# A change to a kernel

A Trainium2 kernel in raw Bass. Each change is traced through the code before it is run; then its result is given, and at the end why.

## The inputs

From the reference program:

~~~python
kernel_name = 'mk_flamingo_gated_d1_seqx_r4_4e4fe0'
~~~

The reference program's inputs, by name, type and shape:

~~~text
x: float32 [2, 1024, 256]
ctx_768: float32 [2, 64, 192]
g_xattn: float32 [1]
g_ffn: float32 [1]
L0_xattn_g_x: float32 [256]
L0_xattn_b_x: float32 [256]
L0_xattn_g_c: float32 [192]
L0_xattn_b_c: float32 [192]
L0_xattn_Wq: float32 [256, 1024]
L0_xattn_Wk: float32 [192, 1024]
L0_xattn_Wv: float32 [192, 1024]
L0_xattn_Wo: float32 [1024, 256]
L0_ffn_router_w: float32 [256, 8]
L0_ffn_router_b: float32 [8]
L0_ffn_w1: float32 [8, 256, 512]
L0_ffn_b1: float32 [8, 512]
L0_ffn_w2: float32 [8, 512, 256]
L0_ffn_b2: float32 [8, 256]
L0_ffn_sw1: float32 [2, 256, 512]
L0_ffn_sb1: float32 [2, 512]
L0_ffn_sw2: float32 [2, 512, 256]
L0_ffn_sb2: float32 [2, 256]
~~~

## The kernel

This version passes the check below. Parts that the changes do not touch are left out, as marked.

~~~python
import numpy as np
import concourse.bass as bass
from concourse import mybir
from contextlib import ExitStack
F32 = mybir.dt.float32
F32R = mybir.dt.float32r
I32 = mybir.dt.int32
U32 = mybir.dt.uint32
ALU = mybir.AluOpType
ACT = mybir.ActivationFunctionType
AX = mybir.AxisListType
P = 128
BATCH, SEQ, D = 2, 1024, 256
TOK = BATCH * SEQ
NT = TOK // P
TPB = SEQ // P
KD = D // P
# ... lines 18 to 21 left out
E, S, HID = 8, 2, 512
HC = HID // P
SHC = S * HC
TOPK = 2
SLOT_TILES = TOK * TOPK // P + E - 1
SLOTS = SLOT_TILES * P
SUB = 256
TPS = SUB // P
NSUB = TOK // SUB
EARLY = 6
PAIRS = SHC // 2
# ... lines 33 to 37 left out
GROUPS = ((0, 4), (4, 8), (8, NT))
RANK_TILES = NT // 2
RANKED = (slice(0, RANK_TILES), slice(RANK_TILES, NT))
LEAD = 4
# ... lines 42 to 47 left out
def build(nc, x, ctx, g_xattn, g_ffn, g_x, b_x, g_c, b_c, Wq, Wk, Wv, Wo,
          router_w, router_b, w1, b1, w2, b2, sw1, sb1, sw2, sb2, out):
    st = ExitStack()
    with st:
        def sb(name, shape, dt=F32):
            return st.enter_context(nc.sbuf_tensor(name, shape, dt))
        def sem(name):
            return st.enter_context(nc.semaphore(name))
        psum = st.enter_context(nc.psum_tensor("psum", [P, 8 * BANK], F32))
        bank = [psum[:, i * BANK:(i + 1) * BANK] for i in range(8)]
# ... lines 58 to 60 left out
        HT_WORDS, W_WORDS, SW_WORDS = SHC * SUB, E * HC * D, S * KD * HID
        AT_X = 0
        AT_COLS = AT_X + NT * D
        AT_Y = AT_COLS + 2 * KD * SUB
        AT_YT = AT_Y + 2 * KC * INNER
        AT_W = AT_YT + KD * TOK
        AT_SW = AT_W + 2 * W_WORDS
        AT_STEP = AT_SW + 4 * SW_WORDS
# ... lines 69 to 82 left out
        yT = at_words("yT", [P, NT, KD, P], AT_YT)
# ... lines 84 to 88 left out
        w2_raw = at_words("w2_raw", [P, E, HC, D], AT_W2)
        w2_s = split("w2", [P, E, HC, D], AT_W2_HI, AT_W2)
# ... lines 91 to 93 left out
        sw2_s = [v[:, SW_WORDS:].rearrange("p (m n) -> p m n", m=SHC) for v in sw_s]
# ... lines 95 to 98 left out
        def row_of(word, specs):
            got = []
            for name, shape, dt in specs:
                got.append(at_words(name, shape, word, dt))
                word += int(np.prod(shape[1:]))
                word = -(-word // 8) * 8
            return got, word
        (ctx_sb, cn, cnT, kbd, wqT), end = row_of(AT_W + 2 * A_WORDS, [
            ("ctx_sb", [P, CDIM], F32), ("cn", [P, CDIM], F32), ("cnT", [P, KC, P], F32),
            ("kbd", [P, NPAIR, BATCH, P], F32), ("wqT", [P, NPAIR, KD, P], F32)])
# ... lines 109 to 116 left out
        PADT, PADE = RANK_TILES // 2, E // 2
# ... lines 118 to 140 left out
        run_t, run_e = ((run_a0, run_a1), (run_b0, run_b1)), (run_e0, run_e1)
# ... lines 142 to 146 left out
        early = shared_buffers("early", AT_COLS, AT_STEP)
        SUB_WORDS = 2 * KD * SUB + 4 * SUB + 2 * HT_WORDS
        late = shared_buffers("late", AT_W + W_WORDS, AT_W + W_WORDS + 2 * KD * SUB)
        final = shared_buffers("final", AT_W + W_WORDS + SUB_WORDS, AT_W2)
# ... lines 151 to 160 stand in the diff
        sb1_col = vec_col[:, 0:SHC]
        gx_col, bx_col = (vec_col[:, SHC + i * KD:SHC + (i + 1) * KD] for i in range(2))
        gc_col, bc_col = (cvec_col[:, i * KC:(i + 1) * KC] for i in range(2))
        b1_col = vec_col[:, NVEC - E * HC:]
# ... lines 165 to 183 left out
        ld_ctx, ld_cvec, ld_k, ld_v, ld_o, ld_small, ld_gate, ld_b2 = (
            sem(n) for n in ("ld_ctx", "ld_cvec", "ld_k", "ld_v", "ld_o", "ld_small", "ld_gate", "ld_b2"))
        NX, NQ = 4, 2
        ld_q = [sem(f"ld_q{i}") for i in range(NQ)]
        ld_x = [sem(f"ld_x{i}") for i in range(NX)]
        ld_sw, ld_w1, ld_w2 = (sem(n) for n in ("ld_sw", "ld_w1", "ld_w2"))
        consts, consts_a, counters, zeros_ready, names_filled, rows_zeroed, b2_hi, b2_ready = (
            sem(n) for n in ("consts", "consts_a", "counters", "zeros_ready", "names_filled", "rows_zeroed", "b2_hi",
                             "b2_ready"))
        cst_ready, cmv_ready, cve_ready, crc_ready, cn_ready, cnt_psum, cnt_ready = (
            sem(n) for n in ("cst_ready", "cmv_ready", "cve_ready", "crc_ready", "cn_ready", "cnt_psum", "cnt_ready"))
        kv_zeroed, cvec_psum, cvec_ready, vec_psum, vec_ready, kv_psum, kv_ready, wqt_psum, wqt_ready = (
            sem(n) for n in ("kv_zeroed", "cvec_psum", "cvec_ready", "vec_psum", "vec_ready", "kv_psum", "kv_ready",
                             "wqt_psum", "wqt_ready"))
        wqt_act = sem("wqt_act")
        fold_psum, fold_hi, fold_lo, vw_psum, vw_hi, vw_lo = (
            sem(n) for n in ("fold_psum", "fold_hi", "fold_lo", "vw_psum", "vw_hi", "vw_lo"))
        st1_ready, mv1_ready, r1_step, r1_ready, tg_ready, htg_ready = (
            sem(n) for n in ("st1_ready", "mv1_ready", "r1_step", "r1_ready", "tg_ready", "htg_ready"))
        z_ready, zt_psum, xn_raw_ready, xn_hi_ready, xn_ready, s_psum, max_ready, sub_ready, exp_ready = (
            sem(n) for n in ("z_ready", "zt_psum", "xn_raw_ready", "xn_hi_ready", "xn_ready", "s_psum", "max_ready",
                             "sub_ready", "exp_ready"))
        half_ready, sum_ready, rcp_ready, p_ready, pt_psum, pt_hi_ready, pt_lo_ready, o_psum = (
            sem(n) for n in ("half_ready", "sum_ready", "rcp_ready", "p_ready", "pt_psum", "pt_hi_ready", "pt_lo_ready",
                             "o_psum"))
        x1_ready, st2_ready, mv2_ready, ve2_ready, r2_ready, y_ready = (
            sem(n) for n in ("x1_ready", "st2_ready", "mv2_ready", "ve2_ready", "r2_ready", "y_ready"))
# ... lines 211 to 221 stand in the diff
        names_ready, weights_kept, scattered = sem("names_ready"), sem("weights_kept"), sem("scattered")
        pair_summed, summed = sem("pair_summed"), sem("summed")
        table_loaded = [sem(f"table_loaded{i}") for i in range(IN_FLIGHT)]
        got = [sem(f"got{i}") for i in range(NT // GROUP_OUT)]
        xsl_loaded = [sem(f"xsl_loaded{i}") for i in range(2)]
        xt_psum, xt_hi, xt_lo, b1_ready, h_psum, h_ready, ht_psum, ht_raw, ht_hi, ht_lo, ye_psum, ye_ready = (
            sem(n) for n in ("xt_psum", "xt_hi", "xt_lo", "b1_ready", "h_psum", "h_ready", "ht_psum", "ht_raw", "ht_hi",
                             "ht_lo", "ye_psum", "ye_ready"))
        y_stored = [sem(f"y_stored{i}") for i in range(2)]
        bias_psum = sem("bias_psum")
        out_ready, out_stored = sem("out_ready"), sem("out_stored")
# ... lines 233 to 243 left out
        LOOP0, LOOP1 = LEAD, NT - LEAD
# ... lines 245 to 254 left out
        def attention(eng, step, before={}):
            for i in range(STEPS.start, LOOP0):
                if i in before:
                    before[i]()
                step(i, i % 2, lambda t: 0 <= t < NT, i)
            with eng.Fori(0, (LOOP1 - LOOP0) // TOGETHER) as j:
                for u in range(TOGETHER):
                    step(LOOP0 + u + j * TOGETHER, u % 2, lambda t: True, None)
            for i in range(LOOP1, STEPS.stop):
                if i in before:
                    before[i]()
                step(i, i % 2, lambda t: 0 <= t < NT, i)
        SW_PIECES = LOOP1 - LOOP0
        SW_PIECE = 2 * SW_WORDS // SW_PIECES
        SPLIT = 2
# ... lines 270 to 283 stand in the diff
        ROUTED1 = SLOT_TILES - 2
        UNROLL = 8
        assert (ROUTED1 - ROUTED0) % UNROLL == 0 and UNROLL % IN_FLIGHT == 0
# ... lines 287 to 291 left out
        def routed(eng, step, before={}):
# ... lines 293 to 311 left out
        def _(sp):
# ... lines 313 to 347 left out
            sp.wait_ge(pos_ready, TOPK * len(RANKED))
            sp.wait_ge(names_filled, 16)
            sp.dma_start(w2_raw[:, :, :, :], w2.rearrange("e (m p) n -> p e m n", p=P)).then_inc(ld_w2, 16)
# ... lines 351 to 378 left out
        def _(pool):
# ... lines 380 to 405 left out
            def twice_first(n_group):
                first, end = GROUPS[n_group]
                g, n = slice(first, end), n_group * 6
                pool.wait_ge(mv1_ready, end)
                nc.gpsimd.tensor_scalar(ve1[:, g], mv1[:, g, 1], EPS, None, ALU.add).then_inc(r1_step, 1)
# ... lines 411 to 414 left out
            def twice_last(n_group):
                first, end = GROUPS[n_group]
# ... lines 417 to 420 left out
                nc.gpsimd.tensor_scalar(rq[:, g], rq[:, g], EPS, None, ALU.add).then_inc(r1_step, 1)
# ... lines 422 to 425 left out
            def twice(n_group):
                twice_first(n_group)
                twice_last(n_group)
            def beside_last():
# ... lines 430 to 432 left out
            def step(i, par, has, fixed):
# ... lines 434 to 440 left out
                if has(i - 1):
                    pool.wait_ge(mv2_ready, i)
                    nc.gpsimd.tensor_tensor(ve2[:, q:q + 1], mv2[:, q, 1:2], eps_col[:, :], ALU.add).then_inc(ve2_ready, 1)
# ... lines 444 to 454 left out
                def split_columns():
                    if has(i + 3):
                        pool.wait_ge(xn_hi_ready, i + 4)
                        nc.gpsimd.tensor_tensor(xn_lo[:, q, :, :], xn_raw[:, q, :, :], xn_hi[:, q, :, :].bitcast(F32),
                                                ALU.subtract).then_inc(xn_ready, 1)
# ... lines 460 to 467 left out
                if fixed == -1:
                    twice_last(2)
                if fixed is None:
                    piece = bass.ds((i - LOOP0) * SW_PIECE, SW_PIECE)
# ... lines 472 to 478 stand in the diff
                                        cols_h[:, :, :, :].bitcast(F32), ALU.subtract).then_inc(cols_ready, 1)
            turns = [(n, k, t) for n in range(len(RANKED)) for k in range(TOPK) for t in range(NT)[RANKED[n]]]
            def name(first, end):
                for n, k, t in turns[first:end]:
                    pool.wait_ge(pos_ready, n * TOPK + k + 1)
                    if (n, k, t) == turns[0]:
                        pool.wait_ge(names_filled, 16)
                        pool.wait_ge(names_ready, 2 * TOPK)
# ... lines 487 to 506 stand in the diff
                    pool.wait_ge(xt_psum, s - 1)
                nc.gpsimd.indirect_dma_start(xsl[:, s % 2, :], None, y_rows,
                                             bass.IndirectOffsetOnAxis(ap=table[:, s, 0:1].bitcast(I32), axis=0)
                                             ).then_inc(xsl_loaded[s % 2], 16)
            def scatter(s):
                pool.wait_ge(ye_ready, s + 1)
                nc.gpsimd.indirect_dma_start(y_tok, bass.IndirectOffsetOnAxis(ap=table[:, s, 1:2].bitcast(I32), axis=0),
# ... lines 514 to 527 stand in the diff
                if s >= 3:
                    scatter(s - 3)
            for s in range(SLOT_TILES - 3, SLOT_TILES):
                scatter(s)
        @block.scalar
        def _(act):
# ... lines 534 to 589 left out
            def step(i, par, has, fixed):
# ... lines 591 to 633 left out
                if fixed is None:
                    act.wait_ge(ld_sw, 32)
                    piece = bass.ds((i - LOOP0) * SW_PIECE, SW_PIECE)
                    nc.scalar.activation(sw_s[0][:, piece], sw_raw[:, piece], ACT.Copy).then_inc(sw_hi_ready, 1)
            def columns(c, buffers):
                nc.scalar.activation(buffers[0][0][:, :, :, :], yT[:, bass.ds(c * TPS, TPS), :, :], ACT.Copy
                                     ).then_inc(cols_hi, 1)
            def w1_copy(e):
                if e == 0:
                    act.wait_ge(ld_w1, 16)
                nc.scalar.activation(w1_s[0][:, e, :, :], w1_raw[:, e, :, :], ACT.Copy).then_inc(w1_hi_ready, 1)
            W2_FREE = {1: 0, 2: 0, 3: 0, 4: 0, 5: 2, 6: 4, 7: 6, 0: 6}
            def w2_copy(e):
                if e == W2_SPLIT[0]:
                    act.wait_ge(ld_w2, 16)
# ... lines 649 to 658 stand in the diff
                        last = nc.scalar.activation(stage[:, j % 2, u, :], bank[2 + j][:, u * SUB:(u + 1) * SUB], ACT.Gelu,
                                                    bias=sb1_col[:, 2 * j + u:2 * j + u + 1])
# ... lines 661 to 668 stand in the diff
            def warm_gelu():
                nc.scalar.activation(warm[:, :], minus_half[:, 0:1], ACT.Gelu)
            def exponent(n):
                act.wait_ge(dif_ready, n + 1)
                nc.scalar.activation(ex[:, RANKED[n]], dif[:, RANKED[n]], ACT.Exp).then_inc(ex_ready, 1)
            def first_columns():
                act.wait_ge(yt_ready, TPS)
# ... lines 676 to 682 stand in the diff
            columns(1, early)
            exponent(1)
            warm_gelu()
            def copies(c):
                return ([lambda e=e: w1_copy(e) for e in W1_HI.get(c, ())]
# ... lines 688 to 696 stand in the diff
                nc.scalar.activation(xsT_hi[:, :, :], bank[par][:, 0:D].rearrange("p (k n) -> p k n", k=KD), ACT.Copy
                                     ).then_inc(xt_hi, 1)
            def output(s, par):
# ... lines 700 to 704 left out
            def step(s, par, u):
# ... lines 706 to 716 left out
                for m in range(HC):
                    last = nc.scalar.activation(hr[:, m, :], bank[4 + par][:, m * P:(m + 1) * P], ACT.Gelu,
                                                bias=b1_cur[:, par, m:m + 1])
# ... lines 720 to 726 stand in the diff
            columns(LAST, final)
            output(SLOT_TILES - 1, (SLOT_TILES - 1) % 2)
            shared(EARLY, late)
            shared(LAST, final)
        @block.tensor
        def _(pe):
# ... lines 733 to 768 left out
            def fold(half):
                for n in FOLD_HALVES[half]:
                    if n in WQ_DVE:
                        pe.wait_ge(wqt_ready, WQ_DVE.index(n) + 1)
                    if n in WQ_ACT:
                        pe.wait_ge(wqt_act, WQ_ACT.index(n) + 1)
# ... lines 775 to 807 left out
            def step(i, par, has, fixed):
# ... lines 809 to 892 left out
            def hidden(c, buffers, pairs=range(PAIRS)):
                (cols_h, cols_l), _, _ = buffers
                pe.wait_ge(cols_ready, c + 1)
                for j in pairs:
                    if not peeled(c) or c >= 1:
                        pe.wait_ge(sh_raw, (c - 1) * PAIRS + (j + 1))
                    for u in range(2):
                        s, hc = (2 * j + u) // HC, (2 * j + u) % HC
                        n = 0
                        for w_part, x_part in ((sw1_s[0], cols_h), (sw1_s[1], cols_h), (sw1_s[0], cols_l)):
                            for k in range(KD):
                                last = nc.tensor.matmul(bank[2 + j][:, u * SUB:(u + 1) * SUB],
                                                        w_part[:, s, k, hc * P:(hc + 1) * P], x_part[:, :, k, :],
                                                        start=(n == 0), stop=(n == 3 * KD - 1))
                                n += 1
                    last.then_inc(sh_psum, 1)
# ... lines 909 to 921 left out
            def project(c, buffers, with_bias=True, with_later=False, middle=None, acc=ACC, bias=None):
                _, _, (hT_h, hT_l) = buffers
                def products(j, h_part, w_parts, start=False, stop=False):
                    for t in range(TPS):
                        for m in (2 * j, 2 * j + 1):
                            for w_part in w_parts:
                                last = nc.tensor.matmul(bank[acc + t][:, 0:D], h_part[:, m, t * P:(t + 1) * P],
                                                        w_part[:, m, :],
                                                        start=start and m == 2 * j and w_part is w_parts[0],
# ... lines 931 to 944 stand in the diff
                            nc.tensor.matmul(bank[acc + t][:, 0:D], bias_w[:, slot, t * P:(t + 1) * P], bias_rows[:, :],
                                             start=False, stop=False)
                        if with_later:
                            later_biases(c)
# ... lines 949 to 954 stand in the diff
                fold(0)
                fold(1)
            COUNTS = RANK_TILES * E
            def count_choices(n, ahead, totals):
                pe.wait_ge(chosen_ready, n + 1)
                group = chosen[:, RANKED[n], :].rearrange("p t e -> p (t e)")
                nc.tensor.matmul(ahead, before[:, :], group, start=True, stop=True)
                nc.tensor.matmul(totals, ones[:, :], group, start=True, stop=True).then_inc(count_psum, 1)
# ... lines 963 to 974 stand in the diff
            project(1, early, with_bias=False)
            def shared_step(c, buffers, with_later=False, middle=None):
                hidden(c, buffers, HALVES[0])
                bias_columns(c, 2 if with_later else 1)
# ... lines 979 to 1003 left out
            def step(s, par, u):
# ... lines 1005 to 1015 left out
                if not peeled(s) or s + 1 < SLOT_TILES:
                    fetch(s + 1, u + 1)
# ... lines 1018 to 1025 stand in the diff
                if not peeled(s) or s >= 2:
                    pe.wait_ge(ht_raw, s - 1)
                for m in range(HC):
                    last = nc.tensor.transpose(bank[4 + par][:, m * P:(m + 1) * P], hs[:, m * P:(m + 1) * P], ident[:, :])
# ... lines 1030 to 1033 left out
            pe.wait_ge(w1_ready, E)
            pe.wait_ge(sh_raw, EARLY * PAIRS)
# ... lines 1036 to 1044 left out
            pe.wait_ge(sh_raw, LAST * PAIRS + TPS)
            project(LAST, final, acc=LAST_ACC, bias=(EARLY, 1))
        @block.vector
        def _(dve):
# ... lines 1049 to 1058 left out
            def rank_tables():
                for r in (*run_t[0], *run_t[1], *run_e):
                    nc.vector.memset(r[:, :, :] if len(r.shape) == 3 else r[:, :], 0.0).then_inc(tables_ready, 1)
                dve.wait_ge(counters, 4)
                nc.vector.tensor_copy(iota_e[:, :], iota_e_i[:, :]).then_inc(tables_ready, 1)
                nc.vector.tensor_copy(iota_tile[:, :], iota_tile_i[:, :]).then_inc(tables_ready, 1)
                nc.vector.tensor_copy(iota_slot[:, :], iota_slot_i[:, :]).then_inc(tables_ready, 1)
                dve.wait_ge(tables_ready, TABLES - 1)
                nc.vector.tensor_scalar(first_row[:, :], iota_e[:, :], float(TOK), None, ALU.mult).then_inc(tables_ready, 1)
# ... lines 1068 to 1083 left out
            def fold_rest(half):
                for n in FOLD_HALVES[half]:
# ... lines 1086 to 1089 left out
                    nc.vector.tensor_tensor(part[1], bank[FOLD_BANK + n % 4].rearrange("p (c b n) -> p c b n", c=2, b=BATCH),
                                            part[0].bitcast(F32), ALU.subtract).then_inc(fold_lo, 1)
# ... lines 1092 to 1095 left out
            def values_rest(pieces):
                for n in pieces:
# ... lines 1098 to 1100 left out
                    nc.vector.tensor_tensor(VW[1][:, b, c:c + 2, :], bank[VW_BANKS[n]].rearrange("p (c n) -> p c n", c=2),
                                            VW[0][:, b, c:c + 2, :].bitcast(F32), ALU.subtract).then_inc(vw_lo, 1)
            def small_things():
# ... lines 1104 to 1112 left out
            def step(i, par, has, fixed):
# ... lines 1114 to 1122 left out
                if has(i + 4):
# ... lines 1124 to 1130 left out
                    nc.vector.tensor_scalar(zbuf[:, par, :], xs_all[:, at(t), :].rearrange("p a d -> p (a d)"),
                                            mv1[:, at(t), 0:1].rearrange("p a d -> p (a d)"), r1[:, at(t)],
                                            ALU.subtract, ALU.mult).then_inc(z_ready, 1)
# ... lines 1134 to 1139 left out
                    nc.vector.bn_aggr(mv2[:, q, :], st2[:, q, :]).then_inc(mv2_ready, 1)
                if has(i):
                    dve.wait_ge(pt_psum, i * 2 + 2)
# ... lines 1143 to 1148 stand in the diff
                    alone()
                    dve.wait_ge(half_ready, i + 2)
                    nc.vector.tensor_reduce(sm[:, q, :], half_sum[:, :, :], AX.X, ALU.add).then_inc(sum_ready, 1)
# ... lines 1152 to 1169 left out
                if has(i - 2):
# ... lines 1171 to 1173 left out
                    nc.vector.tensor_tensor(lg[:, par, :], bank[0][:, 0:E], rb_bc[:, :], ALU.add).then_inc(l_ready, 1)
# ... lines 1175 to 1177 left out
                if has(i + 2):
# ... lines 1179 to 1181 left out
                    nc.vector.tensor_tensor(Eb[par][:, :, :], scores, mx[:, par, :].unsqueeze(2).broadcast_to([P, H, CTX]),
                                            ALU.subtract).then_inc(sub_ready, 1)
# ... lines 1184 to 1188 left out
            dve.wait_ge(r1_ready, 1)
            count = [0]
            def link(ins):
# ... lines 1192 to 1197 stand in the diff
                    dve.wait_ge(tables_ready, TABLES)
                dve.wait_ge(top_kept, 2 * (n + 1) * RANK_TILES)
                nc.vector.tensor_tensor(dif[:, g], val[:, g, 1], val[:, g, 0], ALU.subtract).then_inc(dif_ready, 1)
                for k in range(TOPK):
                    link(nc.vector.tensor_tensor(oh[:, k, g, :], iota_e[:, :].unsqueeze(1).broadcast_to([P, RANK_TILES, E]),
                                                 idx[:, g, k].unsqueeze(2).broadcast_to([P, RANK_TILES, E]), ALU.is_equal))
                nc.vector.tensor_tensor(chosen[:, g, :], oh[:, 0, g, :], oh[:, 1, g, :], ALU.add).then_inc(chosen_ready, 1)
            def weigh(n):
                g = RANKED[n]
                dve.wait_ge(ex_ready, n + 1)
                link(nc.vector.tensor_scalar(den[:, g], ex[:, g], 1.0, None, ALU.add))
                link(nc.vector.reciprocal(prob[:, 0, g], den[:, g]))
                link(nc.vector.tensor_tensor(prob[:, 1, g], ex[:, g], prob[:, 0, g], ALU.mult))
                if n == 0:
# ... lines 1212 to 1229 stand in the diff
                                                 runs[a][:, PADT - d:PADT + RANK_TILES - d, :], ALU.add))
                    a, d = 1 - a, 2 * d
                assert a == 1
                dve.wait_ge(rank_read, n + 1)
                link(nc.vector.tensor_tensor(place[:, g, :], place[:, g, :], runs[a][:, PADT:, :], ALU.add))
            def position(n, k):
                g = RANKED[n]
                link(nc.vector.tensor_tensor(picked[:, k, g, :], oh[:, k, g, :], place[:, g, :], ALU.mult))
# ... lines 1238 to 1262 stand in the diff
                        comb_cur[:, n, :, :].rearrange("p t (n e) -> p t n e", n=COPIES)[:, :, :, 0:BIAS_ROWS],
                        comb[:, bass.ds(b * TPS, TPS), :].unsqueeze(2).broadcast_to([P, TPS, COPIES, BIAS_ROWS]))
                last.then_inc(comb_ready, 1)
            def bias_split(c, steps=1):
# ... lines 1267 to 1271 left out
                nc.vector.tensor_tensor(part, src[GAP:2 * GAP], part.bitcast(F32), ALU.subtract).then_inc(cur_ready, 1)
            def add_shared(c, t, done):
                dve.wait_ge(acc_psum, c * TPS + (t + 1))
                row = xs_all[:, at(c * TPS + t), :].rearrange("p a d -> p (a d)")
                nc.vector.scalar_tensor_tensor(row, bank[6 + t][:, 0:D], half_tg[:, 0:1], row, ALU.mult, ALU.add
                                               ).then_inc(done, 1)
            def add_later(c):
                dve.wait_ge(bias_psum, c - DELAY + 1)
                for t in range(TPS):
# ... lines 1281 to 1294 stand in the diff
            link(nc.vector.tensor_reduce(tiles_e[:, :], full_tile[:, :, :], AX.X, ALU.add))
            link(nc.vector.tensor_copy(run_e[0][:, PADE:], tiles_e[:, :]))
            f, d = 0, 1
            while d < E:
                link(nc.vector.tensor_tensor(run_e[1 - f][:, PADE:], run_e[f][:, PADE:], run_e[f][:, PADE - d:PADE + E - d],
# ... lines 1300 to 1315 stand in the diff
            link(nc.vector.tensor_reduce(moved_f[:, :], moved[:, :, :], AX.X, ALU.add))
            link(nc.vector.tensor_tensor(moved_f[:, :], moved_f[:, :], iota_slot[:, :], ALU.add))
            nc.vector.tensor_copy(name_tile[:, :], moved_f[:, :]).then_inc(routed_all, 1)
            dve.wait_ge(routed_all, 1)
            for t in range(TPS):
                add_shared(1, t, acc_free)
# ... lines 1322 to 1337 stand in the diff
                    add_later(c)
            def rests(c):
                return ([lambda e=e: w1_rest(e) for e in W1_LO.get(c, ())]
                        + [lambda e=e: w2_rest(e) for e in W2_LO.get(c, ())])
            def add_step(c):
# ... lines 1343 to 1355 stand in the diff
            bias_weights(EARLY, LAST)
            def turned(s, par):
                dve.wait_ge(xt_hi, s + 1)
                nc.vector.tensor_tensor(xsT_lo[:, :, :], bank[par][:, 0:D].rearrange("p (k n) -> p k n", k=KD),
                                        xsT_hi[:, :, :].bitcast(F32), ALU.subtract).then_inc(xt_lo, 1)
# ... lines 1361 to 1364 left out
            def step(s, par, u):
                if not peeled(s) or s >= 2:
                    dve.wait_ge(ht_raw, s - 1)
                nc.vector.tensor_copy(b1_cur[:, par, :], b1_col[:, bass.ds(expert(u) * HC, HC)]).then_inc(b1_ready, 1)
                dve.wait_ge(h_psum, s + 1)
                nc.vector.tensor_copy(hs[:, :], bank[2 + par][:, :]).then_inc(h_ready, 1)
# ... lines 1371 to 1384 left out
            def add_got(n):
                g = GROUPS_OUT[n]
                dve.wait_ge(got[g], 16 * TOPK)
                nc.vector.tensor_tensor(y_got[0][:, group(g), :], y_got[0][:, group(g), :], y_got[1][:, group(g), :],
                                        ALU.add).then_inc(pair_summed, 1)
                dve.wait_ge(pair_summed, n + 1)
                nc.vector.tensor_tensor(xs_all[:, group(g), :], xs_all[:, group(g), :], y_got[0][:, group(g), :],
                                        ALU.add).then_inc(summed, 1)
            def add_last(c, acc):
                for t in range(TPS):
                    dve.wait_ge(acc_psum, c * TPS + (t + 1))
                    nc.vector.scalar_tensor_tensor(xs_all[:, c * TPS + t, :], bank[acc + t][:, 0:D], half_tg[:, 0:1],
                                                   xs_all[:, c * TPS + t, :], ALU.mult, ALU.add).then_inc(out_ready, 1)
# ... lines 1398 to 1424 left out
~~~

## The check

Each version is built for the chip and then run in the instruction-level simulator with its race detector on. The run must end, and the outputs must be finite and agree with the reference within bounds. A version can fail by a data race, a semaphore race, a deadlock, NaN or inf, wrong values, a read of memory that it has not written, or a refusal by the build. The simulator fills memory that was never written with NaN and refuses most reads of bytes that still belong to an earlier tile.

## Change 1, to the kernel above

~~~diff
--- before.py
+++ after.py
@@ -151,10 +151,12 @@
         y_got = [at_words(f"y_got{i}", [P, NT, D], AT_W + i * NT * D) for i in range(2)]
         assert 2 * NT * D <= W_WORDS and SUB_WORDS + 2 * KD * SUB <= W_WORDS
         assert 4 * SUB + 2 * HT_WORDS <= W_WORDS
-        (xsl, xsT_hi, xsT_lo, hs, hr, hr_hi, hr_lo, ysl), end = row_of(AT_STEP, [
-            ("xsl", [P, 2, D], F32), ("xsT_hi", [P, KD, P], F32R), ("xsT_lo", [P, KD, P], F32R),
-            ("hs", [P, HID], F32), ("hr", [P, HC, P], F32), ("hr_hi", [P, 2, HC, P], F32R),
-            ("hr_lo", [P, 2, HC, P], F32R), ("ysl", [P, 2, D], F32)])
+        (hs, hr, xsl, xsT_hi, xsT_lo, ysl, hr_hi, hr_lo), end = row_of(AT_STEP, [
+            ("hs", [P, HID], F32), ("hr", [P, HC, P], F32), ("xsl", [P, 2, D], F32),
+            ("xsT_hi", [P, KD, P], F32R), ("xsT_lo", [P, KD, P], F32R), ("ysl", [P, 2, D], F32),
+            ("hr_hi", [P, 2, HC, P], F32R), ("hr_lo", [P, 2, HC, P], F32R)])
+        PAIR_WORDS = 2 * SUB
+        assert 2 * D == PAIR_WORDS and 2 * KD * P == PAIR_WORDS and HID + HC * P == 4 * SUB
         assert end <= AT_W2
         ident = sb("ident", [P, P])
         vec_col, cvec_col = sb("vec_col", [P, NVEC]), sb("cvec_col", [CK, NCVEC])
@@ -211,11 +213,12 @@
         y_kept = [sem(f"y_kept{i}") for i in range(2)]
         yt_psum, yt_ready, l_psum, l_ready, val_ready, idx_ready, top_kept = (
             sem(n) for n in ("yt_psum", "yt_ready", "l_psum", "l_ready", "val_ready", "idx_ready", "top_kept"))
-        sw_hi_ready, sw_ready, w1_hi_ready, w1_ready, w2_hi_ready, w2_dve, w2_pool = (
-            sem(n) for n in ("sw_hi_ready", "sw_ready", "w1_hi_ready", "w1_ready", "w2_hi_ready", "w2_dve", "w2_pool"))
-        tables_ready, rank_read = sem("tables_ready"), sem("rank_read")
+        sw_hi_ready, sw_ready, w1_hi_ready, w1_ready, w2_hi_ready, w2_ready = (
+            sem(n) for n in ("sw_hi_ready", "sw_ready", "w1_hi_ready", "w1_ready", "w2_hi_ready", "w2_ready"))
+        tables_ready, rank_read, runs_ready = sem("tables_ready"), sem("rank_read"), sem("runs_ready")
         route, chosen_ready, count_psum, dif_ready, ex_ready, pos_ready, routed_all = (
             sem(n) for n in ("route", "chosen_ready", "count_psum", "dif_ready", "ex_ready", "pos_ready", "routed_all"))
+        first_pair_used = sem("first_pair_used")
         cols_hi, cols_ready, comb_ready, ct_psum, bias_hi, cur_ready, sh_psum, sh_raw, sh_hi, sh_lo, acc_psum, acc_free = (
             sem(n) for n in ("cols_hi", "cols_ready", "comb_ready", "ct_psum", "bias_hi", "cur_ready", "sh_psum", "sh_raw",
                              "sh_hi", "sh_lo", "acc_psum", "acc_free"))
@@ -270,14 +273,13 @@
         W1_HI = {1: (0, 1, 2), 2: (3, 4, 5), 3: (6, 7)}
         W2_HI = {3: (1,), 4: (2, 3, 4, 5), 5: (6, 7)}
         W1_LO = {2: (0, 1, 2), 3: (3, 4, 5), 4: (6, 7)}
-        W2_LO = {4: (1,), 5: (2, 3, 4)}
+        W2_LO = {4: (1, 2), 5: (3, 4, 5, 6)}
         W2_SPLIT = (1, 2, 3, 4, 5, 6, 7, 0)
-        W2_POOL, W2_DVE = (5, 6), (1, 2, 3, 4, 7, 0)
         LATER = (0, 1)
-        NAMED_FIRST = 3
-        NAMED_BESIDE = ((0, 1, 1, 1, 3), (1, 1, 1, 1, 0))
+        NAMED_FIRST, NAMED_PACE = 4, 2
         DELAY = 3
         HALVES = (range(0, PAIRS // 2), range(PAIRS // 2, PAIRS))
+        FIRST_PAIRS = (range(0, 1), range(1, 3), range(3, PAIRS))
         def turn_of(c):
             return c - len(LATER)
         ROUTED0 = 5
@@ -472,7 +474,7 @@
                     pool.wait_ge(sw_hi_ready, i - (LOOP0 - 1))
                     nc.gpsimd.tensor_tensor(sw_s[1][:, piece], sw_raw[:, piece], sw_s[0][:, piece].bitcast(F32),
                                             ALU.subtract).then_inc(sw_ready, 1)
-            (cols_h, cols_l), stage, (hT_h, hT_l) = early
+            cols_h, cols_l = early[0]
             def columns_rest(c):
                 pool.wait_ge(cols_hi, c + 1)
                 nc.gpsimd.tensor_tensor(cols_l[:, :, :, :], yT[:, c * TPS:(c + 1) * TPS, :, :],
@@ -487,20 +489,10 @@
                     pool.wait_ge(weights_kept, n + 1)
                     nc.gpsimd.indirect_dma_start(names, bass.IndirectOffsetOnAxis(ap=pos[:, k, t:t + 1], axis=0),
                                                  named[:, k, t, :], None).then_inc(scattered, 16)
-            attention(pool, step, {-2: lambda: twice(1), NT - 2: beside_last, NT: lambda: name(0, NAMED_FIRST)})
-            done = NAMED_FIRST
-            for c in LATER:
-                for j in range(PAIRS):
-                    pool.wait_ge(sh_hi, c * PAIRS + j + 1)
-                    pair = slice(2 * j, 2 * j + 2)
-                    nc.gpsimd.tensor_tensor(hT_l[:, pair, :], stage[:, j % 2, :, :], hT_h[:, pair, :].bitcast(F32),
-                                            ALU.subtract).then_inc(sh_lo, 1)
-                    name(done, done + NAMED_BESIDE[c][j])
-                    done += NAMED_BESIDE[c][j]
-                columns_rest(c + 1)
-                name(done, done + NAMED_BESIDE[c][PAIRS])
-                done += NAMED_BESIDE[c][PAIRS]
-            name(done, len(turns))
+            attention(pool, step, {-2: lambda: twice(1), NT - 3: beside_last, NT: lambda: name(0, NAMED_FIRST)})
+            for n in range(NAMED_FIRST, len(turns), NAMED_PACE):
+                pool.wait_ge(sh_hi, 2 + (n - NAMED_FIRST) // NAMED_PACE)
+                name(n, n + NAMED_PACE)
             def gather(s):
                 pool.wait_ge(table_loaded[s % IN_FLIGHT], 16 * (s // IN_FLIGHT + 1))
                 if s >= 2:
@@ -514,14 +506,10 @@
                                              ysl[:, s % 2, :], None).then_inc(y_stored[s % 2], 16)
             for kept in y_kept:
                 pool.wait_ge(kept, 16 * NT // 2)
-            pool.wait_ge(sh_lo, EARLY * PAIRS - 1)
+            pool.wait_ge(sh_lo, (EARLY - 1) * PAIRS + 1)
+            pool.wait_ge(first_pair_used, 1)
             gather(0)
-            pool.wait_ge(sh_lo, EARLY * PAIRS)
             gather(1)
-            for e in W2_POOL:
-                pool.wait_ge(w2_hi_ready, W2_SPLIT.index(e) + 1)
-                nc.gpsimd.tensor_tensor(w2_s[1][:, e, :, :], w2_raw[:, e, :, :], w2_s[0][:, e, :, :].bitcast(F32),
-                                        ALU.subtract).then_inc(w2_pool, 1)
             for s in range(SLOT_TILES):
                 if s + 2 < SLOT_TILES:
                     gather(s + 2)
@@ -649,10 +637,12 @@
                 if W2_FREE[e]:
                     act.wait_ge(cols_ready, W2_FREE[e])
                 nc.scalar.activation(w2_s[0][:, e, :, :], w2_raw[:, e, :, :], ACT.Copy).then_inc(w2_hi_ready, 1)
-            def shared(c, buffers, pairs=range(PAIRS), copies=()):
+            def shared(c, buffers, pairs=range(PAIRS), copies=(), ahead=None):
                 _, stage, (hT_h, _) = buffers
                 for j in pairs:
                     act.wait_ge(sh_psum, c * PAIRS + (j + 1))
+                    if j == PAIRS - 1 and ahead:
+                        ahead()
                     if not (peeled(c) and (c in (0, LAST) and j < 2)):
                         act.wait_ge(sh_lo, c * PAIRS + (j - 1))
                     for u in range(2):
@@ -661,8 +651,8 @@
                     last.then_inc(sh_raw, 1)
                     act.wait_ge(sh_raw, c * PAIRS + (j + 1))
                     nc.scalar.activation(hT_h[:, 2 * j:2 * j + 2, :], stage[:, j % 2, :, :], ACT.Copy).then_inc(sh_hi, 1)
-                    if j < len(copies):
-                        copies[j]()
+                    for copy in copies[2:] if j == PAIRS - 1 else copies[j:j + 1] if j < 2 else ():
+                        copy()
             def fold_all_out():
                 fold_out(0)
                 fold_out(1)
@@ -676,7 +666,7 @@
                 act.wait_ge(names_filled, 16)
                 columns(0, early)
             attention(act, step, {-3: fold_all_out, -2: values_blocks,
-                                  LOOP1 + 1: lambda: exponent(0), NT - 2: first_columns, NT - 1: warm_gelu,
+                                  LOOP1 + 1: lambda: exponent(0), NT - 3: first_columns, NT - 1: warm_gelu,
                                   NT: lambda: shared(0, early, range(1, 2)),
                                   NT + 1: lambda: shared(0, early, range(2, PAIRS))})
             act.wait_ge(yt_ready, NT)
@@ -688,9 +678,7 @@
                         + [lambda e=e: w2_copy(e) for e in W2_HI.get(c, ())])
             act.wait_ge(o_psum, NT)
             for c in range(1, EARLY):
-                shared(c, early, copies=copies(c))
-                if c + 1 < EARLY:
-                    columns(c + 1, early)
+                shared(c, early, copies=copies(c), ahead=(lambda: columns(c + 1, early)) if c + 1 < EARLY else None)
             w2_copy(0)
             def turned(s, par):
                 act.wait_ge(xt_psum, s + 1)
@@ -720,7 +708,7 @@
                 last.then_inc(ht_raw, 1)
                 act.wait_ge(ht_raw, s + 1)
                 nc.scalar.activation(hr_hi[:, par, :, :], hr[:, :, :], ACT.Copy).then_inc(ht_hi, 1)
-            act.wait_ge(sh_lo, EARLY * PAIRS)
+            act.wait_ge(sh_lo, (EARLY - 1) * PAIRS + 2)
             turned(0, 0)
             routed(act, step)
             output(SLOT_TILES - 2, SLOT_TILES % 2)
@@ -931,14 +919,15 @@
                                                         stop=stop and m == 2 * j + 1)
                         if stop:
                             last.then_inc(acc_psum, 1)
+                    return last
                 turn, slot = bias or (c, 0)
                 if acc == ACC:
                     pe.wait_ge(acc_free, c * TPS + TPS)
                 for j in range(PAIRS):
-                    if j == PAIRS - 1 and middle:
-                        middle()
                     pe.wait_ge(sh_hi, c * PAIRS + (j + 1))
-                    products(j, hT_h, sw2_s, start=(j == 0))
+                    used = products(j, hT_h, sw2_s, start=(j == 0))
+                    if j == 0 and middle:
+                        used.then_inc(first_pair_used, 1)
                     if j == 1 and with_bias:
                         pe.wait_ge(cur_ready, turn_of(turn) + 1)
                         for t in range(TPS):
@@ -949,6 +938,8 @@
                     if j >= 1:
                         pe.wait_ge(sh_lo, c * PAIRS + j)
                         products(j - 1, hT_l, sw2_s[0:1])
+                if middle:
+                    middle()
                 pe.wait_ge(sh_lo, c * PAIRS + PAIRS)
                 products(PAIRS - 1, hT_l, sw2_s[0:1], stop=True)
             def fold_all():
@@ -963,12 +954,13 @@
             def first_counts():
                 pe.wait_ge(sub_ready, NT - 1)
                 count_choices(0, bank[2][:, 0:COUNTS], bank[2][:, COUNTS:2 * COUNTS])
-            def hidden_first(half):
+            def hidden_first(n):
                 pe.wait_ge(rank_read, 1)
                 pe.wait_ge(sw_ready, SW_PIECES)
-                hidden(0, early, HALVES[half])
+                hidden(0, early, FIRST_PAIRS[n])
             attention(pe, step, {-3: fold_all, -2: value_heads, -1: values,
-                                 LOOP1 + 2: first_counts, NT - 1: lambda: hidden_first(0), NT: lambda: hidden_first(1)})
+                                 LOOP1 + 2: first_counts,
+                                 **{NT - 1 + n: lambda n=n: hidden_first(n) for n in range(len(FIRST_PAIRS))}})
             project(0, early, with_bias=False)
             count_choices(1, bank[0][:, 0:COUNTS], bank[1][:, 0:COUNTS])
             hidden(1, early)
@@ -1018,8 +1010,7 @@
                     turn(s + 1, 1 - par)
                 if not peeled(s) or s >= 2:
                     if peeled(s) and s == 2:
-                        pe.wait_ge(w2_dve, len(W2_DVE))
-                        pe.wait_ge(w2_pool, len(W2_POOL))
+                        pe.wait_ge(w2_ready, E)
                         pe.wait_ge(acc_free, EARLY * TPS + 2)
                     give(s - 2, par, u - 2)
                 pe.wait_ge(h_ready, s + 1)
@@ -1143,6 +1134,8 @@
                     dve.wait_ge(pt_hi_ready, i + 1)
                     nc.vector.tensor_tensor(pt_lo[:, :, :], psum[:, 6 * BANK:8 * BANK].rearrange("p (c n) -> p c n", c=NPAIR),
                                             pt_hi[:, :, :].bitcast(F32), ALU.subtract).then_inc(pt_lo_ready, 1)
+                if fixed == NT - 2:
+                    read_counts(0, bank[2][:, 0:COUNTS], bank[2][:, COUNTS:2 * COUNTS])
                 if fixed == -1:
                     values_rest(range(0, VW_FIRST))
                 if has(i + 1):
@@ -1192,6 +1185,17 @@
                 count[0] += 1
                 ins.then_inc(route, 1)
                 dve.wait_ge(route, count[0])
+            def columns_rest(c, buffers):
+                cols_h, cols_l = buffers[0]
+                dve.wait_ge(cols_hi, c + 1)
+                nc.vector.tensor_tensor(cols_l[:, :, :, :], yT[:, bass.ds(c * TPS, TPS), :, :],
+                                        cols_h[:, :, :, :].bitcast(F32), ALU.subtract).then_inc(cols_ready, 1)
+            def hidden_rest(c, j, buffers):
+                _, stage, (hT_h, hT_l) = buffers
+                dve.wait_ge(sh_hi, c * PAIRS + (j + 1))
+                pair = slice(2 * j, 2 * j + 2)
+                nc.vector.tensor_tensor(hT_l[:, pair, :], stage[:, j % 2, :, :], hT_h[:, pair, :].bitcast(F32),
+                                        ALU.subtract).then_inc(sh_lo, 1)
             def choose(n):
                 g = RANKED[n]
                 if n == 0:
@@ -1212,18 +1216,21 @@
                     dve.wait_ge(names_ready, 2 * TOPK)
                 nc.vector.tensor_scalar(named[:, :, g, 2], prob[:, :, g], tg[:, 1:2], None, ALU.mult
                                         ).then_inc(weights_kept, 1)
-            def rank(n, ahead, totals):
+            def read_counts(n, ahead, totals):
                 g = RANKED[n]
-                runs = run_t[n]
                 ahead, totals = (v.rearrange("p (t e) -> p t e", t=RANK_TILES) for v in (ahead, totals))
                 dve.wait_ge(count_psum, n + 1)
                 link(nc.vector.tensor_tensor(tot[:, g, :], totals,
                                              first_row[:, :].unsqueeze(1).broadcast_to([P, RANK_TILES, E]), ALU.subtract))
-                link(nc.vector.tensor_copy(runs[0][:, PADT:, :], totals))
+                nc.vector.tensor_copy(run_t[n][0][:, PADT:, :], totals).then_inc(runs_ready, 1)
                 nc.vector.tensor_tensor(place[:, g, :], ahead, tot[:, g, :], ALU.subtract).then_inc(rank_read, 1)
+            def rank(n):
+                g = RANKED[n]
+                runs = run_t[n]
+                dve.wait_ge(runs_ready, n + 1)
                 if n:
-                    link(nc.vector.tensor_tensor(runs[0][:, PADT, :], runs[0][:, PADT, :], run_t[n - 1][1][:, PADT + RANK_TILES - 1, :],
-                                                 ALU.add))
+                    link(nc.vector.tensor_tensor(runs[0][:, PADT, :], runs[0][:, PADT, :],
+                                                 run_t[n - 1][1][:, PADT + RANK_TILES - 1, :], ALU.add))
                 a, d = 0, 1
                 while d < RANK_TILES:
                     link(nc.vector.tensor_tensor(runs[1 - a][:, PADT:, :], runs[a][:, PADT:, :],
@@ -1238,25 +1245,16 @@
                 link(nc.vector.tensor_reduce(pos_f[:, k, g], picked[:, k, g, :], AX.X, ALU.add))
                 nc.vector.tensor_copy(pos[:, k, g], pos_f[:, k, g]).then_inc(pos_ready, 1)
             COUNTS = RANK_TILES * E
-            def first_ranks():
-                rank(0, bank[2][:, 0:COUNTS], bank[2][:, COUNTS:2 * COUNTS])
-            def first_weights():
+            def first_places():
+                rank(0)
                 position(0, 0)
                 weigh(0)
+            def last_places():
+                position(0, 1)
+                hidden_rest(0, 0, early)
             attention(dve, step, {-2: fold_and_statistics,
-                                  LOOP1: lambda: choose(0), LOOP1 + 1: small_things, LOOP1 + 2: first_ranks,
-                                  LOOP1 + 3: first_weights, LOOP1 + 4: lambda: position(0, 1)})
-            def columns_rest(c, buffers):
-                cols_h, cols_l = buffers[0]
-                dve.wait_ge(cols_hi, c + 1)
-                nc.vector.tensor_tensor(cols_l[:, :, :, :], yT[:, bass.ds(c * TPS, TPS), :, :],
-                                        cols_h[:, :, :, :].bitcast(F32), ALU.subtract).then_inc(cols_ready, 1)
-            def hidden_rest(c, j, buffers):
-                _, stage, (hT_h, hT_l) = buffers
-                dve.wait_ge(sh_hi, c * PAIRS + (j + 1))
-                pair = slice(2 * j, 2 * j + 2)
-                nc.vector.tensor_tensor(hT_l[:, pair, :], stage[:, j % 2, :, :], hT_h[:, pair, :].bitcast(F32),
-                                        ALU.subtract).then_inc(sh_lo, 1)
+                                  LOOP0 - 2: small_things, LOOP1: lambda: choose(0),
+                                  NT - 1: first_places, NT: last_places, NT + 1: lambda: hidden_rest(0, 1, early)})
             def bias_weights(*subs):
                 for n, b in enumerate(subs):
                     last = nc.vector.tensor_copy(
@@ -1281,14 +1279,19 @@
                     row = xs_all[:, at((c - DELAY) * TPS + t), :].rearrange("p a d -> p (a d)")
                     nc.vector.scalar_tensor_tensor(row, bank[1][:, t * D:(t + 1) * D], half_tg[:, 0:1], row, ALU.mult,
                                                    ALU.add)
+            hidden_rest(0, 2, early)
+            hidden_rest(0, 3, early)
+            columns_rest(1, early)
             choose(1)
             weigh(1)
             dve.wait_ge(htg_ready, 1)
             for t in range(TPS):
                 add_shared(0, t, acc_free)
-            rank(1, bank[0][:, 0:COUNTS], bank[1][:, 0:COUNTS])
-            for k in range(TOPK):
-                position(1, k)
+            read_counts(1, bank[0][:, 0:COUNTS], bank[1][:, 0:COUNTS])
+            rank(1)
+            position(1, 0)
+            hidden_rest(1, 0, early)
+            position(1, 1)
             upto = run_t[1][1][:, PADT:, :]
             link(nc.vector.tensor_tensor(full_tile[:, :, :], upto[:, RANK_TILES - 1, :].unsqueeze(2).broadcast_to([P, E, NT]),
                                          iota_tile[:, :].unsqueeze(1).broadcast_to([P, E, NT]), ALU.is_gt))
@@ -1300,16 +1303,20 @@
                                              ALU.add))
                 f, d = 1 - f, 2 * d
             ends = run_e[f][:, PADE:]
+            hidden_rest(1, 1, early)
             for k in range(TOPK):
                 link(nc.vector.tensor_tensor(ohp[:, k, :, :], oh[:, k, :, :],
                                              prob[:, k, :].unsqueeze(2).broadcast_to([P, NT, E]), ALU.mult))
             link(nc.vector.tensor_tensor(place[:, :, :], ohp[:, 0, :, :], ohp[:, 1, :, :], ALU.add))
             link(nc.vector.memset(comb[:, :, :], 1.0))
             link(nc.vector.tensor_scalar(comb[:, :, 0:E], place[:, :, :], float(S), None, ALU.mult))
+            hidden_rest(1, 2, early)
+            columns_rest(2, early)
             link(nc.vector.tensor_tensor(passed[:, :, :], iota_slot[:, :].unsqueeze(2).broadcast_to([P, SLOT_TILES, E - 1]),
                                          ends[:, 0:E - 1].unsqueeze(1).broadcast_to([P, SLOT_TILES, E - 1]), ALU.is_ge))
             link(nc.vector.tensor_reduce(emap_f[:, :], passed[:, :, :], AX.X, ALU.add))
             link(nc.vector.tensor_copy(emap[:, :], emap_f[:, :]))
+            hidden_rest(1, 3, early)
             link(nc.vector.tensor_scalar(unused[:, :], tiles_e[:, :], -1.0, float(NT), ALU.mult, ALU.add))
             link(nc.vector.tensor_tensor(moved[:, :, :], passed[:, :, :],
                                          unused[:, 0:E - 1].unsqueeze(1).broadcast_to([P, SLOT_TILES, E - 1]), ALU.mult))
@@ -1322,16 +1329,18 @@
             def w2_rest(e):
                 dve.wait_ge(w2_hi_ready, W2_SPLIT.index(e) + 1)
                 nc.vector.tensor_tensor(w2_s[1][:, e, :, :], w2_raw[:, e, :, :], w2_s[0][:, e, :, :].bitcast(F32),
-                                        ALU.subtract).then_inc(w2_dve, 1)
+                                        ALU.subtract).then_inc(w2_ready, 1)
             def w1_rest(e):
                 dve.wait_ge(w1_hi_ready, e + 1)
                 nc.vector.tensor_tensor(w1_s[1][:, e, :, :], w1_raw[:, e, :, :], w1_s[0][:, e, :, :].bitcast(F32),
                                         ALU.subtract).then_inc(w1_ready, 1)
-            def hidden_rests(c, buffers, with_later=False, rests=()):
+            def hidden_rests(c, buffers, with_later=False, rests=(), ahead=None):
                 for j in range(PAIRS):
                     hidden_rest(c, j, buffers)
                     if j == 1 and not (peeled(c) and c == LAST):
                         bias_split(c, 2 if with_later or (peeled(c) and c == EARLY) else 1)
+                    if j == PAIRS - 2 and ahead:
+                        columns_rest(ahead, buffers)
                     if j < len(rests):
                         rests[j]()
                 if with_later:
@@ -1343,13 +1352,11 @@
                 for t in range(TPS):
                     add_shared(c, t, acc_free)
             bias_weights(SPLIT)
-            hidden_rests(SPLIT, early, rests=rests(SPLIT))
-            columns_rest(SPLIT + 1, early)
+            hidden_rests(SPLIT, early, rests=rests(SPLIT), ahead=SPLIT + 1)
             for c in range(DELAY, DELAY + len(LATER)):
                 bias_weights(c, c - DELAY)
                 add_step(c - 1)
-                hidden_rests(c, early, with_later=True, rests=rests(c))
-                columns_rest(c + 1, early)
+                hidden_rests(c, early, with_later=True, rests=rests(c), ahead=c + 1)
             bias_weights(EARLY - 1)
             add_step(EARLY - 2)
             hidden_rests(EARLY - 1, early, rests=rests(EARLY - 1))
~~~

### Trace

1. Hunks in order.
- Layout: `row_of(AT_STEP, ...)` is reordered to hs, hr, xsl, xsT_hi, xsT_lo, ysl, hr_hi, hr_lo, with asserts.
- Semaphores: `w2_ready` replaces `w2_dve`/`w2_pool`; `runs_ready` and `first_pair_used` are new.
- Constants: `W2_LO`, `NAMED_FIRST, NAMED_PACE = 4, 2`, `FIRST_PAIRS`.
- Pool: loses the `hT_l` and `w2` subtractions and later `columns_rest`; naming is paced by `sh_hi`; `beside_last` moves to NT-3; the gather waits change.
- ACT: `shared` gets `ahead` and a new copy schedule; `first_columns` moves to NT-3; the first `turned` wait is lowered.
- PE: `products` returns its last matmul and `project` moves `middle`; the first hidden pairs fall in three hooks; `w2_ready >= E`.
- DVE: `read_counts` is split from `rank`; `small_things` moves; `hidden_rest` and `columns_rest` are threaded through the routing; `ahead` is added.

2. Layout in words from AT_STEP. The sizes (`4 * SUB + 2 * HT_WORDS`), the parameter order and the new asserts suggest that `shared_buffers` puts stage at 0-1024, `hT_h` at 1024-3072 and `hT_l` at 3072-5120; its body is left out. A pair is 512 words. The new row is hs 0-512, hr 512-1024, xsl 1024-1536, xsT_hi/lo 1536-2048, ysl 2048-2560, hr_hi 2560-3584, hr_lo 3584-4608. So xsl is `hT_h` pair 0, xsT pair 1, ysl pair 2, hr_hi pair 3 plus `hT_l` pair 0, hr_lo `hT_l` pairs 1 and 2. The end falls from no limit: the total is unchanged.

3. Does `gather(0)` overwrite pair 0 of sub 5 too early? Its readers are the DVE `hidden_rest(5, 0)` and the PE `products(0, hT_h, ...)`. Pool waits `sh_lo >= (EARLY - 1) * PAIRS + 1` = 21, which is exactly that DVE subtraction, and `first_pair_used >= 1`, placed on the last matmul at j=0. The Trainium skill's TensorE page says MATMULs complete in program order, so all earlier pair-0 reads are done. `gather(1)` also stays in pair 0. The call that gives `middle` is left out; the counter needs it to be sub 5's, the only place where a first turn belongs.

4. xsT: ACT waits `sh_lo >= 22` and, in `turned`, `xt_psum >= 1`. DVE has read pair 1 at 22. `middle` now follows the whole j loop, so a turn issued there comes after `products(1, hT_h)`. hs is written by DVE after its own `hidden_rest(5, 3)`. hr, hr_hi and ysl follow transposes or products after `project(5)`; hr_lo follows `ht_hi`. These close.

5. Can moving `middle` deadlock? A turn there needs `gather(0)`, which needs j=0 of the same project and `sh_lo` 21, both earlier. DVE reaches `sh_lo` 24 without waiting for that project's end. Closed as far as printed.

6. Count of `sh_lo`. All increments are now DVE's: (0,0) before step NT, (0,1) before NT+1, (0,2), (0,3), (1,0) after `position(1, 0)`, (1,1), (1,2), (1,3) among the routing, then subs 2 onward. The order is c*4+j+1, as every wait expects.

7. First trips. PE issues pair 0 before step 15, pairs 1 and 2 before 16, pair 3 before 17. ACT takes pair 1 before 16, pairs 2 and 3 before 17; pair 0's place is left out. ACT j=2 and j=3 wait `sh_lo` 1 and 2, and DVE gives those before its steps 16 and 17. DVE waits `sh_hi` 1 and 2 there, for ACT work that precedes ACT step 17. No printed cycle arises. Pairs 2 and 3 use banks 4 and 5, no earlier than before.

8. `read_counts(0)` sits inside DVE step 14. Its `count_psum` 1 comes from PE's hook before step 14, which needs `chosen_ready` from DVE's hook before 12 and `sub_ready >= 15`, given at DVE step 12. The same DVE step has already waited `pt_psum` of PE step 14, after that hook. Names `COUNTS`, `read_counts`, `link` and `count` are bound before `attention(dve, ...)` runs.

9. Is the unlinked copy safe? `tensor_copy(run_t[n][0]...)` increments `runs_ready`, and PE waits only `rank_read` on the next DVE instruction. The skill's PSUM page says the VectorE queue is strict FIFO; the copy's PSUM read precedes the place write's completion. The SBUF result is guarded separately: `dve.wait_ge(runs_ready, n + 1)`. `tot` is read after a `link`. Each operation has one PSUM input.

10. `ahead`. ACT at j=3 waits `sh_psum` c*4+4, so every matmul of `hidden(c)` has read both cols parts; only then `columns(c + 1)`. The DVE part waits `cols_hi`. For c=1: ACT emits columns(2) before its `sh_lo >= 6` wait; DVE asks for `cols_hi` 3 after `hidden_rest(1, 2)`, so neither waits on the other in a circle. For c=4 the same pattern gives `cols_ready` 6, which `w2_copy(7)` at c=5 needs. Pool's single `cols_ready` increment (sub 0) precedes DVE's through PE and ACT. The lambda reads c within its own iteration.

11. Post-attention DVE: `columns_rest(1)` waits `cols_hi` 2, from ACT after attention. `choose(1)` precedes `weigh(1)`; `add_shared(0, t)` needs project(0), whose `sh_lo` 4 is already given. `read_counts(1)` follows PE's second count. `project(1)` needs `acc_free` 4, given by `add_shared(0)`, and `sh_lo` 8, before DVE's `add_shared(1)`. No cycle.

12. Copies: j=0 and j=1 take one, j=3 takes `copies[2:]`; for four copies all are emitted. `W2_LO` gives 1 to 6; the calls for 7 and 0 are left out, yet the old `len(W2_DVE)` = 6 counted 1, 2, 3, 4, 7, 0, so they exist. Sum 8 = E. `rests(4)` and `rests(5)` have four entries, matching j<4.

13. Naming: 32 turns; 4 first, then n = 4, 6, ..., 30 in 14 trips, waiting `sh_hi` 2 to 15. Value 15 is sub 3, pair 2. Nothing printed before it waits on `scattered`. `pos_ready` 3 and 4 come during sub 1. All 32 are issued.

14. Unseen: `small_things` moves from step 13 to step 2, and its waits and buffers are left out; so are the attention buffers that might share words with `hT_l`, now written before DVE's step 16, and `beside_last`. ACT's `first_columns` and Pool's hook move together to NT-3, with `yt_ready` 2 long met. The printed lines show no fault there.

15. No fault was met. The riskiest new access is the gather into `hT_h` pair 0 while project(5) still runs; `pool.wait_ge(first_pair_used, 1)` with `sh_lo` 21 closes it. Remaining doubt lies in the early `small_things` and unseen aliasing. The forecast is a pass.

Verdict before the run: it passes the check (chance of passing: 80 in 100).

### Result

The version deadlocked.

~~~text
DeadlockException: Deadlock detected!
simulate(): machine quiescent with 45 timeline(s) still parked — deadlock:
  core 0 I-1861: parked on SemWait { wait: SyncWait { sync_type: semaphore, id: 179, ant_name: Some("yt_psum"), wait_mode: sem_ge_imm, wait_value: Some(15), wait_reg: None }, receive_overhead_ns: 4 }
  core 0 I-220: parked on SemWait { wait: SyncWait { sync_type: semaphore, id: 176, ant_name: Some("y_ready"), wait_mode: sem_ge_imm, wait_value: Some(15), wait_reg: None }, receive_overhead_ns: 0 }
  core 0 I-3641: parked on SemWait { wait: SyncWait { sync_type: semaphore, id: 171, ant_name: Some("x1_ready"), wait_mode: sem_ge_imm, wait_value: Some(15), wait_reg: None }, receive_overhead_ns: 29 }
~~~

## Trying a fix

The three printed waits all want 15, tile 14's count: `x1_ready`, `y_ready` and `yt_psum`; the other 42 parked timelines are cut. So DVE likely stopped before it finished that tile. Its hook at NT - 1 calls `weigh(0)`, which waits `ex_ready` 1, given only by ACT's `exponent(0)`. LOOP1 is NT - LEAD = 12, so LOOP1 + 1 is 13. The change moved `first_columns` to NT - 3, also 13. A dictionary literal keeps the last value of a repeated key, so `exponent(0)` is never emitted. `exponent(1)` comes after ACT's attention, too late. A repair must run both calls. One entry at 13 keeps the old place of the exponent and the new place of the columns. The hook keys of Pool, PE and DVE do not repeat.

~~~diff
--- before.py
+++ after.py
@@ -667,5 +667,5 @@
                 columns(0, early)
             attention(act, step, {-3: fold_all_out, -2: values_blocks,
-                                  LOOP1 + 1: lambda: exponent(0), NT - 3: first_columns, NT - 1: warm_gelu,
+                                  NT - 3: lambda: (exponent(0), first_columns()), NT - 1: warm_gelu,
                                   NT: lambda: shared(0, early, range(1, 2)),
                                   NT + 1: lambda: shared(0, early, range(2, PAIRS))})
~~~

`exponent(0)` waits `dif_ready` 1, which DVE gives in its hook at 12, and that rests on `top_kept` from early tiles; `first_columns` follows it, and Pool's hook at 13 gets `cols_hi`. DVE then passes `weigh(0)`, and no cycle shows. The run stopped before most of the changed order was tried. A race over left-out attention buffers near `hT_l`, or in the routing and gather overlap, could still show. A pass is likelier than not. Chance of passing: 80 in 100.

The patched version passed the check.

The run confirms that emitting `exponent(0)` again ends the deadlock; it does not test the hook order alone, and the patched version was not run on a chip. The patch is a cure: it keeps `first_columns` at `NT - 3` and gives up no part of the change. "given only by ACT's `exponent(0)`" is too strong: `exponent(1)` also increments `ex_ready`, but comes after ACT's attention. That DVE "likely stopped" there rests partly on left-out lines.

## Why change 1 failed

The rule is Python's, read from the code: a dictionary literal with a repeated key keeps the last value and raises no error. Before the change `first_columns` stood at `NT - 2` = 14, so both hooks ran. A chip would hang too (not run): the Trainium skill's page on debugging hangs lists unsatisfiable semaphore waits as a cause of kernel hangs.

The trace in hindsight. Step 14 failed. It took "ACT's `first_columns` and Pool's hook move together to NT-3" as harmless because `yt_ready` 2 was met, without evaluating the neighbouring key in the same literal.

Step 8 checked that DVE names were bound and followed `read_counts(0)`, but no step asked who increments `ex_ready` before `weigh(0)` in `first_places`. Step 7's "DVE gives those before its steps 16 and 17" is also false for this version: DVE never reaches the `sh_hi` waits it describes, because the hook at 15 blocks first. Step 11 counts on `choose(1)` and later work that is never reached. Step 13's "All 32 are issued" is false as well: every turn waits `weights_kept`, which `weigh(0)` raises only after its `ex_ready` wait, so none is issued. Step 15's "No fault was met" falls with these; its forecast of a pass holds only for the patched version.

To carry over. When a change adds or moves a hook in a dictionary whose keys are constant expressions, evaluate every key to a number and look for duplicates, since Python silently keeps only the last. Then confirm that each count the hooks wait for is still reached by emitted increments that do not themselves depend on that wait; here `exponent(1)` was still emitted, but it waits `dif_ready` 2, which `choose(1)` gives only after `weigh(0)`.
